# A change to a kernel

A Trainium2 kernel in raw Bass. Each change is traced through the code before it is run; then its result is given, and at the end why.

## The inputs

From the reference program:

~~~python
kernel_name = 'mk_flamingo_gated_d2_seqx_r4_c130c2'
~~~

The reference program's inputs, by name, type and shape:

~~~text
x: float32 [2, 512, 256]
ctx_1024: float32 [2, 1024, 256]
fside_1x1xSxS2_0: float32 [1, 1, 512, 1024]
mask_BxSxS2_bf1: bool [2, 512, 1024]
g_xattn: float32 [2]
g_ffn: float32 [2]
L0_xattn_wq: float32 [256, 256]
L0_xattn_bq: float32 [256]
L0_xattn_wk: float32 [256, 256]
L0_xattn_bk: float32 [256]
L0_xattn_wv: float32 [256, 256]
L0_xattn_bv: float32 [256]
L0_xattn_wo: float32 [256, 256]
L0_xattn_bo: float32 [256]
L0_ffn_ternary_weight: int32 [256, 256]
L0_ffn_bias: float32 [256]
L0_ffn_act_scale: float32 []
L1_xattn_Wq: float32 [1024, 256]
L1_xattn_Wk: float32 [1024, 256]
L1_xattn_Wv: float32 [1024, 256]
L1_xattn_Wp: float32 [256, 1024]
L1_ffn_gate_w: float32 [1024, 256]
L1_ffn_up_w: float32 [1024, 256]
L1_ffn_down_w: float32 [256, 1024]
L1_ffn_s_in: float32 [1]
L1_ffn_s_in_down: float32 [1]
~~~

## The kernel

This version passes the check below. Parts that the changes do not touch are left out, as marked.

~~~python
from contextlib import ExitStack
import concourse.bass as bass
from concourse import mybir
ALU = mybir.AluOpType
ACT = mybir.ActivationFunctionType
AX = mybir.AxisListType
F32 = mybir.dt.float32
F32R = mybir.dt.float32r
BF16 = mybir.dt.bfloat16
FP8 = mybir.dt.float8e4
U8 = mybir.dt.uint8
U32 = mybir.dt.uint32
I32 = mybir.dt.int32
RMAX = bass.bass_isa.ReduceOp.max
P = 128
B, SQ, SK, D = 2, 512, 1024, 256
DC = D // P
NQT = B * SQ // P
NKT = B * SK // P
QT = SQ // P
KC = SK // P
UT = 4
FF = 1024
BLK = 16
SLICE = 512
NSL = 3 * D * FF // (P * SLICE)
SLICE_STEPS = 14
EPS = 1e-5
MASKED = -(2.0 ** 100)
ROUND = 1.5 * 2.0 ** 23
GRID = 1.5 * 2.0 ** 22
QB = 127.0
FP4_MAX, FP8_MAX = 6.0, 448.0
ACC_E4 = 128.0
MIN_E4 = 2.0 ** -9
class Layer:
    def __init__(self, name, groups, heads, qscale, bias, passes):
        self.name, self.groups, self.heads = name, groups, heads
        self.width = w = P // heads
        self.qscale, self.bias, self.passes = qscale, bias, passes
        self.qtiles = UT // heads
        self.qw = self.qtiles * P
        self.units = QT // self.qtiles
        self.tiles = QT * heads
        self.phases = B * groups
        if passes == 2:
            self.q_slots = [(0, 0), (1, w)]
            self.k_slots = [(0, 0, 0), (0, w, 0), (1, 0, 1), (1, w, 1)]
        else:
            self.q_slots = [(0, 0), (0, w), (1, 2 * w), (1, 3 * w)]
            self.k_slots = [(0, 0, 0), (1, w, 0), (0, 2 * w, 0), (1, 3 * w, 0)]
        self.stack_dmas = heads * (len(self.q_slots) + 2 * len(self.k_slots))
        kinds = "first mid last end".split()
        self.steps = {kind: self.plan(kind) for kind in kinds}
        self.order = {kind: [x for after in self.steps[kind] for x in after if x[0] != "PV"]
                      for kind in kinds}
        self.by_dve = self.units
        self.by_act = len(self.order["mid"]) - self.units
    def plan(self, kind):
        if kind == "end":
            return [[("PV", -1, j) for j in range(UT)] + [("Y", -2), ("R", -1)], [("Y", -1)]]
        steps = []
        for t in range(self.tiles):
            u, j = t // UT, t % UT
            after = []
            if j == UT - 1 and self.exists(u - 2, kind):
                after.append(("Y", u - 2))
            if self.exists(u - 1, kind):
                after.append(("PV", u - 1, j))
            if kind != "last":
                v = UT if self.units == 2 else UT + 1
                after += {0: [("K", 0)], 1: [("K", 1)], 2: [("Q", 0)],
                          v: [("V", 0)], self.units * 2 + 1: [("V", 1)]}.get(t, [])
            if j == UT - 1 and self.exists(u - 1, kind):
                after.append(("R", u - 1))
            steps.append(after)
        return steps
    def exists(self, u, kind):
        return u >= 0 or kind != "first"
    def unit(self, g, b, u):
        return (g, b, u) if u >= 0 else (g if b else g - 1, 1 - b, self.units + u)
    def used(self, phase, what=None, kind="mid"):
        n = 0 if what is None else self.order[kind].index(what) + 1
        return 5 + phase * (self.by_act + self.by_dve) - 3 * (kind != "first") - 5 * (kind == "end") + n
    def taken(self, phase, what=None, kind="mid"):
        n = 0 if what is None else sum(x[0] != "Y" for x in self.order[kind][:self.order[kind].index(what) + 1])
        return 5 + phase * self.by_act - (kind != "first") - 5 * (kind == "end") + n
    def given(self, phase, kind="mid"):
        return 1 + phase * self.by_dve - 2 * (kind != "first")
    def projected(self, phase, what):
        if is_static(phase, 0):
            return PROJECTIONS.index(what) + 1
        return self.taken(phase - 1, what, "first" if is_static(phase, 1) else "mid")
    def run(self, eng, phase):
        phase(0, 0, "first")
        phase(0, 1, "mid")
        with eng.Fori(1, self.groups - 1) as g:
            phase(g, 0, "mid")
            phase(g, 1, "mid")
        phase(self.groups - 1, 0, "mid")
        phase(self.groups - 1, 1, "last")
        phase(self.groups, 0, "end")
def is_static(v, n):
    return isinstance(v, int) and v == n
PROJECTIONS = [("K", 0), ("K", 1), ("Q", 0), ("V", 0), ("V", 1)]
L0 = Layer("l0", 4, 4, 0.25, True, 1)
L1 = Layer("l1", 8, 2, 0.0625, False, 2)
def build(nc, x, ctx, fside, mask, gates, w_l0, wo_l0, b_qk, b_v, b_o, w_tern, b_ffn, act_scale,
          w_l1, wo_l1, w_ff, s_in, s_in_down, ident, out):
    ident_in = ident
    with ExitStack() as st:
        def sb(name, shape, dt=F32):
            return st.enter_context(nc.sbuf_tensor(name, shape, dt))
        sems = {}
        def sem(name):
            sems[name] = st.enter_context(nc.semaphore(name))
            return sems[name]
# ... lines 118 to 144 left out
        def ab(name, shape, dt=F32):
            return big.enter_context(nc.sbuf_tensor(name, shape, dt))
# ... lines 147 to 151 left out
        with nc.sbuf_tensor("stage", [P, 6144], F32) as stage:
            pass
        k_stack = ab("k_stack", [P, B, 4, SK], F32R)
        q_stack = ab("q_stack", [P, B, 4, SQ], F32R)
        raw = ab("raw", [P, 3, SQ])
        halves = ab("halves", [P, 2, 3 * SQ], F32R)
        v_sb = ab("v_sb", [P, B, KC, P])
        attn = ab("attn", [P, B, SQ])
        w_in = ab("w_in", [P, 3, DC, P])
        w_out = ab("w_out", [P, D])
        diag = ab("diag", [P, UT * P])
        rsum = ab("rsum", [P, 2 * P])
        den = ab("den", [P, 2, UT])
        rec = ab("rec", [P, 2, UT])
# ... lines 166 to 178 left out
        def pt_tile(L, t, half):
            j = t % UT
            pt = probsT[:, (t // UT) % 2, :].rearrange("p (c h q) -> p c h q", c=KC, h=L.heads)
            at = (j // L.heads) * P
            return pt[:, half * 4:half * 4 + 4, j % L.heads, at:at + P]
        ff = ExitStack()
        def fb(name, shape, dt=F32):
            return ff.enter_context(nc.sbuf_tensor(name, shape, dt))
# ... lines 187 to 201 left out
        ps = [st.enter_context(nc.psum_tensor(n, s, F32)) for n, s in (
            ("ps_s", [P, 2, SK]), ("ps_t", [P, 2, 512]), ("ps_o", [P, 512]), ("ps_j", [P, 512]))]
        ps_s, ps_t, ps_o, ps_j = ps
# ... lines 205 to 207 left out
        G = {n: st.enter_context(nc.semaphore("s_" + n)) for n in names}
        S = {L.name: {n: st.enter_context(nc.semaphore(f"{L.name}_{n}")) for n in (
# ... lines 210 to 227 left out
        def turn_taken(k):
            if k < FF_W:
                return (G["turn_d"], k // 2 + 1) if k % 2 == 0 else (G["turn_a"], k // 2 + 1)
            return G["turn_a"], FF_W // 2 + k - FF_W + 1
        @block.sync
        def _(sp):
            sp.dma_start(ident[:, :], ident_in).then_inc(G["const"], 16)
            sp.dma_start(ctx_raw, ctx.rearrange("b (t p) d -> p (b t) d", p=P)).then_inc(G["ctx"], 16)
            sp.dma_start(x_sb[:, :, :], x.rearrange("b (t p) d -> p (b t) d", p=P)).then_inc(G["x"], 16)
            def weights(L, dst, src, g, what):
                sp.dma_start(dst[:, :], src[bass.ds(g, 1), :, :].rearrange("a p n -> (a p) n")
                             ).then_inc(S[L.name][what], 16)
            weights(L0, w_in, w_l0, 0, "w")
            weights(L0, w_out, wo_l0, 0, "wo")
            sp.dma_start(mask_u8, mask.rearrange("b (t p) k -> p (b t) k", p=P)).then_inc(G["mask"], 16)
            for dst, src in ((tg[:, :], gates.partition_broadcast(P)),
                             (bqk_sb[:, :, :], b_qk), (bv_sb[:, :], b_v),
                             (bo_sb[:, :], b_o.partition_broadcast(P)),
                             (bf_sb[:, :], b_ffn.partition_broadcast(P)),
                             (sc[:, 0:1], act_scale.partition_broadcast(P)),
                             (sc[:, 1:2], s_in.partition_broadcast(P)),
                             (sc[:, 2:3], s_in_down.partition_broadcast(P)),
                             (tern, w_tern.rearrange("(c p) o -> p c o", p=P))):
                sp.dma_start(dst, src).then_inc(G["small"], 16)
            for half in range(2):
                if half:
                    sp.wait_ge(G["wabs"], 1)
                sp.dma_start(w_abs_in, w_ff[:, half * NSL // 2:(half + 1) * NSL // 2, :]
                             ).then_inc(G["wraw"], 16)
            def load_slice(i):
                sp.wait_ge(G["wfp4"], SLICE_STEPS * i + 8)
                sp.dma_start(w_slice[:, :], w_ff[:, bass.ds(i, 1), :].rearrange("p a n -> p (a n)")
                             ).then_inc(G["wslice"], 16)
            def stack(L, b, nxt):
                s, w = S[L.name], L.width
                if not is_static(nxt, 0):
                    sp.wait_ge(s["scores"], L.tiles * (nxt - 1) + 1)
                for part in range(2):
                    cols = slice(part * 512, (part + 1) * 512)
                    sp.wait_ge(s["split"], 3 * nxt + part + 1)
                    for h in range(L.heads):
                        for half, row, k in L.k_slots:
                            sp.dma_start(k_stack[row:row + w, b, h * L.passes + k, cols].bitcast(F32),
                                         halves[h * w:h * w + w, half, cols].bitcast(F32)
                                         ).then_inc(s["stack"], 16)
                sp.wait_ge(s["split"], 3 * nxt + 3)
                for h in range(L.heads):
                    for half, row in L.q_slots:
                        sp.dma_start(q_stack[row:row + w, b, h, :].bitcast(F32),
                                     halves[h * w:h * w + w, half, SK:].bitcast(F32)
                                     ).then_inc(s["stack"], 16)
            def attention(L, src, src_out):
                s = S[L.name]
                def pair(g, slices=False):
                    if slices:
                        load_slice(2 * g - 2)
                    stack(L, 1, 2 * g + 1)
                    if slices:
                        load_slice(2 * g - 1)
                    if not is_static(g, L.groups - 1):
                        kind = "first" if is_static(g, 0) else "mid"
                        sp.wait_ge(s["use"], L.used(2 * g, ("V", 1), kind))
                        weights(L, w_in, src, g + 1, "w")
                    if not is_static(g, 0):
                        sp.wait_ge(s["use"], L.used(2 * g, ("Y", -1)))
                        weights(L, w_out, src_out, g, "wo")
                    if not is_static(g, L.groups - 1):
                        stack(L, 0, 2 * g + 2)
                stack(L, 0, 0)
                if L is L0:
                    sp.wait_ge(G["mb0"], QT)
                    sp.wait_ge(G["mb1"], QT)
                pair(0)
                with sp.Fori(1, L.groups - 1) as g:
                    pair(g, L is L1)
                pair(L.groups - 1)
            attention(L0, w_l0, wo_l0)
            sp.wait_ge(S["l0"]["max"], L0.tiles * L0.phases)
            sp.dma_start(bias_sb[:, :, :], fside.rearrange("a b (t p) k -> p (a b t) k", p=P)
                         ).then_inc(G["fside"], 16)
            sp.wait_ge(S["l0"]["out_d"], L0.by_dve * L0.phases + 1)
            weights(L1, w_in, w_l1, 0, "w")
            weights(L1, w_out, wo_l1, 0, "wo")
            attention(L1, w_l1, wo_l1)
            o = out.rearrange("b (t p) d -> p (b t) d", p=P)
            for i in range(NQT):
                sp.wait_ge(G["final"], i + 1)
                sp.dma_start(o[:, i, :], x_sb[:, i, :]).then_inc(G["out"], 16)
            sp.wait_ge(G["out"], 16 * NQT)
        @block.gpsimd
        def _(pool):
            pool.memset(ones[:, :], 1.0).then_inc(G["ones"], 1)
            pool.wait_ge(G["const"], 16)
            pool.tensor_copy(ident_bf[:, :], ident[:, :]).then_inc(G["identbf"], 1)
            def split(L, nxt, c):
                s = S[L.name]
                cols = slice(c * SQ, (c + 1) * SQ)
                if not is_static(nxt, 0):
                    pool.wait_ge(s["stack"], 16 * L.stack_dmas * nxt)
                pool.wait_ge(s["out_a"], L.projected(nxt, PROJECTIONS[c]))
                pool.tensor_tensor(halves[:, 1, cols], raw[:, c, :], halves[:, 0, cols].bitcast(F32),
                                   ALU.subtract).then_inc(s["split"], 1)
            def spread(L, ph, u, kind):
                s = S[L.name]
                pool.wait_ge(s["rec"], ph * L.units + u + 2)
                if L.exists(u - 1, kind):
                    pool.wait_ge(s["use"], L.used(ph, ("R", u - 1), kind))
                pool.tensor_tensor(
                    diag[:, :].rearrange("p (t n) -> p t n", n=P),
                    ident[:, :].unsqueeze(1).to_broadcast([P, UT, P]),
                    rec[:, u % 2, :].unsqueeze(2).to_broadcast([P, UT, P]), ALU.mult).then_inc(s["diag"], 1)
            def attention(L):
                s = S[L.name]
                pool.sem_inc(s["diag"], 2)
                for c in range(3):
                    split(L, 0, c)
                if L is L0:
                    pool.wait_ge(G["mask"], 16)
                    for t in range(QT, 2 * QT):
                        pool.tensor_scalar(mask_bias[:, t, :], mask_u8[:, t, :], -MASKED, MASKED,
                                           ALU.mult, ALU.add).then_inc(G["mb1"], 1)
                def phase(g, b, kind):
                    ph = 2 * g + b
                    if kind in ("first", "mid"):
                        for c in range(3):
                            split(L, ph + 1, c)
                    if kind != "end":
                        for u in range(L.units):
                            spread(L, ph, u, kind)
                L.run(pool, phase)
# ... lines 358 to 362 left out
        def _(pe):
            def turn(first, n, pieces, dt, wait):
                for i in range(n):
                    k = first + i
# ... lines 367 to 372 left out
                    for q, piece in enumerate(pieces(i)):
                        mm = pe.transpose(bank[:, q * P:(q + 1) * P], piece,
                                          (ident_bf if dt is BF16 else ident)[:, :])
                    mm.then_inc(G["turn"], 1)
            def rows_first(src, per):
                return lambda i: [src[:, 4 * (i % per) + q, (i // per) * P:(i // per + 1) * P]
                                  for q in range(4)]
            def project(L, what, b):
                kind, part = what
                for i in range(4 if kind == "V" else 1):
                    for c in range(DC):
                        if kind == "V":
                            at = b * SK + (part * 4 + i) * P
                            mm = pe.matmul(ps_j[:, i * P:(i + 1) * P], ctxT[:, c, at:at + P],
                                           w_in[:, 2, c, :], start=(c == 0), stop=(c == DC - 1))
                        elif kind == "K":
                            at = b * SK + part * 512
                            mm = pe.matmul(ps_j[:, :], w_in[:, 1, c, :], ctxT[:, c, at:at + 512],
                                           start=(c == 0), stop=(c == DC - 1))
                        else:
                            mm = pe.matmul(ps_j[:, :], w_in[:, 0, c, :],
                                           xnT[:, c, b * SQ:(b + 1) * SQ],
                                           start=(c == 0), stop=(c == DC - 1))
                mm.then_inc(S[L.name]["use"], 1)
            def scores(L, b, t, n):
                s = S[L.name]
                h, qc = t % L.heads, t // L.heads
                if n is not None:
                    pe.wait_ge(s["max"], n - 1)
                for half in range(2):
                    for k in range(L.passes):
                        mm = pe.matmul(ps_s[:, t % 2, half * 512:(half + 1) * 512],
                                       q_stack[:, b, h, qc * P:(qc + 1) * P],
                                       k_stack[:, b, h * L.passes + k, half * 512:(half + 1) * 512],
                                       start=(k == 0), stop=(k == L.passes - 1))
                mm.then_inc(s["scores"], 1)
            def values(L, g, b, u, part):
                s, w, ph = S[L.name], L.width, 2 * g + b
                k = ph * L.units + u
                _, b, own = L.unit(g, b, u)
                if part == 0:
                    pe.wait_ge(s["copied_d"], UT * (k + 1) + 1)
                    pe.wait_ge(s["copied_a"], UT * (k + 1) + 1)
                    pe.wait_ge(s["attn"], k + 1)
                    pe.wait_ge(s["out_a"], L.projected(ph if u >= 0 else ph - 1, ("V", 1)))
                at = (own % 2) * 256
                pt = probsT[:, own % 2, :].rearrange("p (c h q) -> p c h q", c=KC, h=L.heads)
                for c in range(part * KC // UT, (part + 1) * KC // UT):
                    for h in range(L.heads):
                        mm = pe.matmul(ps_o[h * w:(h + 1) * w, at:at + L.qw],
                                       v_sb[:, b, c, h * w:(h + 1) * w], pt[:, c, h, :],
                                       start=(c == 0), stop=(c == KC - 1), skip_group_check=True)
                if part == UT - 1:
                    mm.then_inc(s["pv"], 1)
            def attention(L):
                s = S[L.name]
                pe.sem_inc(s["turned"], 8)
                pe.sem_inc(s["pv"], 2)
                pe.sem_inc(s["scores"], 1)
                pe.wait_ge(s["w"], 16)
                for i, what in enumerate(PROJECTIONS):
                    if i:
                        pe.wait_ge(s["out_a"], i)
                    project(L, what, 0)
                pe.wait_ge(s["stack"], 16 * L.stack_dmas)
                scores(L, 0, 0, None)
                scores(L, 0, 1, None)
                scores(L, 0, 2, 2)
                def phase(g, b, kind):
                    ph = 2 * g + b
                    by_act, by_dve = L.taken(ph, None, kind), L.given(ph, kind)
                    for t, after in enumerate(L.steps[kind]):
                        n = ph * L.tiles + t
                        if kind != "end":
                            if t + 3 < L.tiles:
                                scores(L, b, t + 3, n + 3)
                            elif kind != "last":
                                if t + 3 == L.tiles:
                                    pe.wait_ge(s["stack"], 16 * L.stack_dmas * (ph + 2))
                                scores(L, 1 - b, t + 3 - L.tiles, n + 3)
                            pe.wait_ge(s["probs"], n + 1)
                            for half in range(2):
                                pe.wait_ge(s["copied_a" if half else "copied_d"], n + 1)
                                for c in range(4):
                                    at = (half * 4 + c) * P
                                    mm = pe.transpose(ps_t[:, half, c * P:(c + 1) * P],
                                                      probs[:, t % 4, at:at + P], ident[:, :])
                                mm.then_inc(s["turned"], 1)
                        for what in after:
                            what_kind, u = what[0], what[1]
                            if what_kind == "PV":
                                values(L, g, b, u, what[2])
                                continue
                            group, batch, own = L.unit(g, b, u)
                            if what_kind == "R":
                                pe.wait_ge(s["diag"], ph * L.units + u + 3)
                            elif what_kind == "Y":
                                pe.wait_ge(s["attn"], ph * L.units + u + 2)
                                pe.wait_ge(s["wo"], 16 * (group + 1))
                            elif what == ("K", 0):
                                pe.wait_ge(s["w"], 16 * (g + b + 1))
                            pe.wait_ge(s["out_a"], by_act)
                            pe.wait_ge(s["out_d"], by_dve)
                            if what_kind == "R":
                                w = L.width
                                for h in range(L.heads):
                                    mm = pe.matmul(ps_j[h * w:(h + 1) * w, 0:L.qw], ones[:, 0:w],
                                                   diag[:, h * L.qw:(h + 1) * L.qw],
                                                   start=True, stop=True, skip_group_check=True)
                                mm.then_inc(s["use"], 1)
                            elif what_kind == "Y":
                                for i in range(L.qtiles):
                                    at = own * L.qw + i * P
                                    mm = pe.matmul(ps_j[:, i * D:(i + 1) * D], attn[:, batch, at:at + P],
                                                   w_out[:, :], start=True, stop=True)
                                mm.then_inc(s["use"], 1)
                            else:
                                project(L, what, 1 - b)
                            if what_kind == "Y":
                                by_dve += 1
                            else:
                                by_act += 1
                L.run(pe, phase)
# ... lines 496 to 507 left out
            for i in range(NQT):
                if i >= 2:
                    pe.wait_ge(G["y0_out"], i - 1)
                for c in range(DC):
                    mm = pe.matmul(ps_s[:, i % 2, 0:D], x_intT[:, c, i * P:(i + 1) * P], w_ffn0[:, c, :],
                                   start=(c == 0), stop=(c == DC - 1))
                mm.then_inc(G["y0"], 1)
            turn(L1_X, 4, rows_first(xn, 2), F32, lambda i: pe.wait_ge(G["xn"], 2 * NQT + 4 * (i % 2) + 4))
            pe.wait_ge(*turn_taken(FF_W - 2))
# ... lines 517 to 522 left out
            def weight_pieces(i):
                m, j = i // 4, i % 4
                if m < 2:
                    return [w_in_rows[:, 8 * m + 4 * (j % 2) + q, (j // 2) * P:(j // 2 + 1) * P] for q in range(4)]
                return [w_ff_rows[:, q % 2, (2 * j + q // 2) * P:(2 * j + q // 2 + 1) * P] for q in range(4)]
            pe.wait_ge(S["l1"]["out_d"], L1.by_dve * L1.phases + 1)
            turn(FF_W, 12, weight_pieces, BF16, lambda i: pe.wait_ge(G["wfp4"], SLICE_STEPS * (NSL + 1)))
            def up(i):
                for j in range(2):
                    if i:
                        pe.wait_ge(G["hid" if j else "silu"], i)
                    for half in range(2):
                        for c in range(DC):
                            mm = pe.matmul(ps_s[:, j, half * 512:(half + 1) * 512],
                                           xqT[:, c, i * P:(i + 1) * P],
                                           guT[:, j, c, half * 512:(half + 1) * 512],
                                           start=(c == 0), stop=(c == DC - 1))
                    mm.then_inc(G["up"], 1)
            def down(i):
                pe.wait_ge(G["quant"], 3 + i)
# ... lines 543 to 545 left out
                for c in range(FF // P):
                    mm = pe.transpose(bank[:, c * P:(c + 1) * P], by_ff[:, i % 2, c * P:(c + 1) * P],
                                      ident_bf[:, :])
                mm.then_inc(G["turn"], 1)
                pe.wait_ge(G["hT"], i + 1)
                if i:
                    pe.wait_ge(G["final"], i)
                for c in range(FF // P):
                    mm = pe.matmul(ps_o[:, 0:D], hT[:, i % 2, c, :], dnT[:, c, :],
                                   start=(c == 0), stop=(c == FF // P - 1))
                mm.then_inc(G["down"], 1)
            def turn_x(half):
                turn(FF_X + 2 * half, 2, lambda c: [by_in[:, 4 * half + q, c * P:(c + 1) * P] for q in range(4)],
                     BF16, lambda c: pe.wait_ge(G["quant"], half + 1))
                pe.wait_ge(*turn_taken(FF_X + 2 * half + 1))
# ... lines 561 to 568 left out
        def _(act):
            def turn_out(first, n, dst):
                for i in range(n):
                    k = first + i
                    if turn_taken(k)[0] is G["turn_a"]:
                        act.wait_ge(G["turn"], k + 1)
                        o, bank = dst(i, ps_t[:, k % 2, :])
                        act.activation(o, bank, ACT.Copy).then_inc(G["turn_a"], 1)
            def attention(L):
                s = S[L.name]
                def exp(t, n, unit, wait):
                    act.wait_ge(s["max"], n + 1)
                    if wait:
                        act.wait_ge(s["rec"], unit)
                    j = t % UT
                    j = (j % L.heads) * L.qtiles + j // L.heads
                    act.activation(probs[:, t % 4, :], probs[:, t % 4, :], ACT.Exp, scale=-1.0,
                                   bias=negmax[:, t % 4:t % 4 + 1],
                                   accum_out=den[:, (t // UT) % 2, j:j + 1]).then_inc(s["probs"], 1)
                def take(what, g, b, nxt):
                    kind, part = what
                    if kind == "V":
                        if not is_static(nxt, 0):
                            act.wait_ge(s["pv"], 2 + L.units * (nxt - 1))
                        act.activation(v_sb[:, b, 4 * part:4 * part + 4, :],
                                       ps_j[:, :].rearrange("p (c n) -> p c n", n=P),
                                       ACT.Copy).then_inc(s["out_a"], 1)
                    else:
                        c = PROJECTIONS.index(what)
                        if not is_static(nxt, 0):
                            act.wait_ge(s["split"], 3 * (nxt - 1) + c + 1)
                            act.wait_ge(s["stack"], 16 * L.stack_dmas * nxt)
                        act.nop(nofuse=True)
                        bias = bqk_sb[:, 0 if kind == "Q" else 1, bass.ds(g, 1)] if L.bias else 0.0
                        scale = L.qscale if kind == "Q" else 1.0
                        act.activation(halves[:, 0, c * SQ:(c + 1) * SQ], ps_j[:, :], ACT.Identity,
                                       bias=bias, scale=scale)
                        act.activation(raw[:, c, :], ps_j[:, :], ACT.Identity, bias=bias,
                                       scale=scale).then_inc(s["out_a"], 1)
                act.sem_inc(s["copied_a"], 1)
                for i, what in enumerate(PROJECTIONS):
                    act.wait_ge(s["use"], i + 1)
                    take(what, 0, 0, 0)
                exp(0, 0, 0, False)
                exp(1, 1, 0, False)
                def take_sums(k, use):
                    act.wait_ge(s["use"], use)
                    act.wait_ge(s["attn"], k + 1)
                    act.activation(rsum[:, 0:L.qw], ps_j[:, 0:L.qw], ACT.Copy).then_inc(s["out_a"], 1)
                def phase(g, b, kind):
                    ph = 2 * g + b
                    if kind == "end":
                        take_sums(ph * L.units - 2, L.used(ph, None, kind))
                        take_sums(ph * L.units - 1, L.used(ph, ("R", -1), kind))
                        return
                    for t in range(L.tiles):
                        n = ph * L.tiles + t
                        if t + 2 < L.tiles:
                            exp(t + 2, n + 2, ph * L.units + (t + 2) // UT, (t + 2) % UT == 0)
                        elif kind != "last":
                            exp(t + 2 - L.tiles, n + 2, (ph + 1) * L.units, t + 2 == L.tiles)
                        if t == 0 and kind != "first":
                            take_sums(ph * L.units - 2, L.used(ph, None, kind))
                        for what in L.steps[kind][t - 1] if t else []:
                            if what[0] == "R":
                                take_sums(ph * L.units + what[1], L.used(ph, what, kind))
                            elif what[0] in ("K", "Q", "V"):
                                act.wait_ge(s["use"], L.used(ph, what, kind))
                                take(what, g + b, 1 - b, ph + 1)
                        act.wait_ge(s["turned"], 8 + 2 * n + 2)
                        act.wait_ge(s["pv"], ph * L.units + t // UT + 1)
                        act.activation(pt_tile(L, t, 1), ps_t[:, 1, :].rearrange("p (c q) -> p c q", q=P),
                                       ACT.Copy).then_inc(s["copied_a"], 1)
                L.run(act, phase)
            def layernorm():
                act.wait_ge(G["var"], ln[0] + 1)
                act.activation(rstd[:, 1, :], rstd[:, 0, :], ACT.Sqrt).then_inc(G["sd"], 1)
                ln[0] += 1
# ... lines 647 to 661 left out
            def weight_out(i, bank):
                m, j = i // 4, i % 4
                bank = bank.bitcast(BF16)[:, 0:512]
                if m < 2:
                    return guT[:, m, j // 2, (j % 2) * 512:(j % 2 + 1) * 512], bank
                return dnT[:, 2 * j:2 * j + 2, :].rearrange("p c n -> p (c n)"), bank
            turn_out(FF_W, 12, weight_out)
            def silu(i):
                act.wait_ge(G["up"], 2 * i + 1)
                if i >= 2:
                    act.wait_ge(G["hid"], i - 1)
                act.activation(sig[:, i % 2, :], ps_s[:, 0, :], ACT.Silu,
                               scale=gsc[:, 3, 0:1]).then_inc(G["silu"], 1)
# ... lines 675 to 688 left out
        def _(dve):
            count = [0]
            def then(ins):
                count[0] += 1
                ins.then_inc(G["dve"], 1)
                dve.wait_ge(G["dve"], count[0])
            def turn_out(first, n, dst):
                for i in range(n):
                    k = first + i
                    if turn_taken(k)[0] is G["turn_d"]:
                        dve.wait_ge(G["turn"], k + 1)
                        o, bank = dst(i, ps_t[:, k % 2, :])
                        dve.tensor_copy(o, bank).then_inc(G["turn_d"], 1)
# ... lines 702 to 738 left out
            def quantise(i, step):
# ... lines 740 to 749 left out
                def blocks(v):
                    return v.rearrange("p (b e) -> p b e", e=BLK)
                def spread(v):
                    return v.unsqueeze(2).to_broadcast([P, SLICE // BLK, BLK])
                if step == 0:
                    ins = dve.tensor_reduce(r[0], blocks(w_slice[:, :]), AX.X, ALU.max,
                                            apply_absolute_value=True)
                elif step == 1:
                    ins = dve.tensor_scalar(r[1], r[0], scales6[:, bass.ds(i, 1)], FP8_MAX, ALU.mult, ALU.min)
                elif step == 2:
                    dve.tensor_scalar(lo, r[1], ACC_E4, None, ALU.min, saturate=False)
                    ins = dve.tensor_scalar(hi, r[1], ACC_E4, 0.5, ALU.max, ALU.mult, saturate=False)
                elif step == 3:
                    ins = dve.scalar_tensor_tensor(out=r[2], in0=hi, scalar=2.0, in1=lo,
                                                   op0=ALU.mult, op1=ALU.add)
                elif step == 4:
                    dve.tensor_scalar(r[3], r[2], -ACC_E4, None, ALU.add)
                    ins = dve.tensor_scalar(r[4], r[2], -ACC_E4, MIN_E4, ALU.add, ALU.max)
                elif step == 5:
                    ins = dve.reciprocal(r[5], r[4])
                elif step == 6:
                    ins = dve.tensor_scalar(r[5], r[5], scales_up[:, bass.ds(i, 1)], None, ALU.mult)
                elif step == 7:
                    ins = dve.tensor_tensor(blocks(a), blocks(w_slice[:, :]), spread(r[5]), ALU.mult)
                elif step == 8:
                    ins = dve.tensor_scalar(m.bitcast(U32), a.bitcast(U32), 0x7F800000, None, ALU.bitwise_and)
                elif step == 9:
                    ins = dve.tensor_scalar(m, m, 1.0, None, ALU.max)
                elif step == 10:
                    ins = dve.scalar_tensor_tensor(out=t, in0=m, scalar=GRID, in1=a, op0=ALU.mult, op1=ALU.add)
                elif step == 11:
                    ins = dve.scalar_tensor_tensor(out=t, in0=m, scalar=-GRID, in1=t, op0=ALU.mult, op1=ALU.add)
                elif step == 12:
                    ins = dve.tensor_scalar(t, t, FP4_MAX, -FP4_MAX, ALU.min, ALU.max)
                else:
                    ins = dve.tensor_tensor(blocks(w_fp4[:, bass.ds(i, 1), :].rearrange("p a n -> p (a n)")),
                                            blocks(t), spread(r[3]), ALU.mult)
                ins.then_inc(G["wfp4"], 1)
            def attention(L, gate):
                s = S[L.name]
                for name in ("rec", "copied_d", "attn", "out_d"):
                    dve.sem_inc(s[name], 1)
                def maxima(b, t, n):
                    dve.wait_ge(s["scores"], n + 2)
                    dve.wait_ge(s["turned"], 8 + 2 * (n - 3))
                    dve.nop(nofuse=True)
                    qc = t // L.heads
                    bias = mask_bias[:, b * QT + qc, :] if L is L0 else bias_sb[:, qc, :]
                    dve.tensor_tensor_reduce(out=probs[:, t % 4, :], in0=ps_s[:, t % 2, :], in1=bias,
                                             scale=-1.0, scalar=3.0e38, op0=ALU.add, op1=ALU.min,
                                             accum_out=negmax[:, t % 4:t % 4 + 1]).then_inc(s["max"], 1)
                def sums(ph, u, n):
                    dve.wait_ge(s["probs"], n + 1)
                    dve.wait_ge(s["diag"], ph * L.units + u + 1)
                    dve.reciprocal(rec[:, u % 2, :], den[:, u % 2, :]).then_inc(s["rec"], 1)
                def normalise(g, b, u, taken):
                    k = (2 * g + b) * L.units + u
                    group, batch, own = L.unit(g, b, u)
                    dve.wait_ge(s["pv"], k + 3)
                    dve.wait_ge(s["out_a"], taken)
                    dst = attn[:, batch, own * L.qw:(own + 1) * L.qw]
                    at = (own % 2) * 256
                    ins = dve.tensor_tensor(dst, ps_o[:, at:at + L.qw], rsum[:, 0:L.qw], ALU.mult)
                    if L.bias:
                        ins.then_inc(s["norm"], 1)
                        dve.wait_ge(s["norm"], k + 1)
                        ins = dve.tensor_scalar(dst, dst, bv_sb[:, bass.ds(group, 1)], None, ALU.add)
                    ins.then_inc(s["attn"], 1)
                def residual(g, b, u, kind):
                    ph = 2 * g + b
                    _, batch, own = L.unit(g, b, u)
                    dve.wait_ge(s["use"], L.used(ph, ("Y", u), kind))
                    dve.wait_ge(s["out_d"], L.by_dve * ph + u + 1)
                    for i in range(L.qtiles):
                        xt = x_sb[:, batch * QT + own * L.qtiles + i, :]
                        ins = dve.scalar_tensor_tensor(out=xt, in0=ps_j[:, i * D:(i + 1) * D], scalar=gate,
                                                       in1=xt, op0=ALU.mult, op1=ALU.add)
                    ins.then_inc(s["out_d"], 1)
                maxima(0, 0, 0)
                maxima(0, 1, 1)
                def phase(g, b, kind):
                    ph = 2 * g + b
                    if kind == "end":
                        normalise(g, b, -2, L.taken(ph, None, kind))
                        residual(g, b, -2, kind)
                        normalise(g, b, -1, L.taken(ph, ("R", -1), kind))
                        residual(g, b, -1, kind)
                        return
                    weights = L is L1 and not isinstance(g, int)
                    for t, after in enumerate(L.steps[kind]):
                        n, u, j = ph * L.tiles + t, t // UT, t % UT
                        if t + 2 < L.tiles:
                            maxima(b, t + 2, n + 2)
                        elif kind != "last":
                            maxima(1 - b, t + 2 - L.tiles, n + 2)
                        if weights:
                            quantise(ph - 2, 2 * t)
                        dve.wait_ge(s["turned"], 8 + 2 * n + 1)
                        dve.wait_ge(s["pv"], ph * L.units + u + 1)
                        dve.tensor_copy(pt_tile(L, t, 0), ps_t[:, 0, :].rearrange("p (c q) -> p c q", q=P)
                                        ).then_inc(s["copied_d"], 1)
                        if j == 0 and L.exists(u - 2, kind):
                            taken = L.taken(ph, ("R", u - 2), kind) if u else L.taken(ph, None, kind)
                            normalise(g, b, u - 2, taken)
                        if j == UT - 1:
                            sums(ph, u, n)
                        for what in after:
                            if what[0] == "Y":
                                residual(g, b, what[1], kind)
                        if weights:
                            quantise(ph - 2, 2 * t + 1)
                L.run(dve, phase)
                dve.wait_ge(s["out_d"], L.by_dve * L.phases + 1)
            dve.wait_ge(G["x"], 16)
            layernorm()
# ... lines 865 to 892 left out
            dve.tensor_scalar(sc[:, 10:11], sc[:, 8:9], 3.0e38, None, ALU.min)
            dve.wait_ge(G["xn"], 2 * NQT - 0 if False else 2 * NQT)
            dve.memset(x_int, 0.0)
            then(dve.tensor_scalar(x_rnd, xn, sc[:, 9:10], ROUND, ALU.mult, ALU.add))
# ... lines 897 to 902 left out
            for i in range(NQT):
                dve.wait_ge(G["y0"], i + 1)
                ins = dve.scalar_tensor_tensor(out=y_tmp[:, i % 2, :], in0=ps_s[:, i % 2, 0:D],
                                               scalar=sc[:, 10:11], in1=bf_sb[:, :],
                                               op0=ALU.mult, op1=ALU.add)
                ins.then_inc(G["y0_out"], 1)
                dve.wait_ge(G["y0_out"], i + 1)
                ins = dve.scalar_tensor_tensor(out=x_sb[:, i, :], in0=y_tmp[:, i % 2, :], scalar=tg[:, 2:3],
# ... lines 911 to 917 left out
            layernorm()
            def fp4(src, n, scale6, scale_up, dst):
                nb = n // BLK
                def blocks(v):
                    return v.rearrange("p (b e) -> p b e", e=BLK)
                def spread(v):
                    return v.unsqueeze(2).to_broadcast([P, nb, BLK])
# ... lines 925 to 950 left out
            def residual(i):
                dve.wait_ge(G["down"], i + 1)
                dve.scalar_tensor_tensor(out=x_sb[:, i, :], in0=ps_o[:, 0:D], scalar=sc[:, 11:12],
                                         in1=x_sb[:, i, :], op0=ALU.mult, op1=ALU.add
                                         ).then_inc(G["final"], 1)
# ... lines 956 to 969 left out
def kernel(**inputs):
# ... lines 971 to 973 left out
    v = {k: np.asarray(a) for k, a in inputs.items()}
    def rows_in(w, groups, heads):
        width = P // heads
        d = w.shape[0] // (groups * heads)
        out = np.zeros((groups, heads, width) + w.shape[1:], w.dtype)
        out[:, :, :d] = w.reshape((groups, heads, d) + w.shape[1:])
        return out.reshape((groups, P) + w.shape[1:])
    def in_weights(ws, L):
        g = [rows_in(w, L.groups, L.heads).transpose(0, 2, 1).reshape(L.groups, DC, P, P) for w in ws]
        return np.ascontiguousarray(np.stack(g, 1).transpose(0, 3, 1, 2, 4)).reshape(L.groups, P, -1)
    def rows_by_partition(w):
        return w.reshape(-1, P, w.shape[1]).transpose(1, 0, 2).reshape(P, -1, SLICE)
# ... lines 986 to 1008 left out
    for name in list(arrays):
        arrays[name + "_dram"] = a = np.ascontiguousarray(arrays.pop(name))
        args[name] = nc.dram_tensor(name + "_dram", a.shape, mybir.dt.from_np(a.dtype), kind="ExternalInput").ap()
    out = nc.dram_tensor("out", v["x"].shape, F32, kind="ExternalOutput").ap()
# ... lines 1013 to 1016 left out
~~~

## The check

Each version is built for the chip and then run in the instruction-level simulator with its race detector on. The run must end, and the outputs must be finite and agree with the reference within bounds. A version can fail by a data race, a semaphore race, a deadlock, NaN or inf, wrong values, a read of memory that it has not written, or a refusal by the build. The simulator fills memory that was never written with NaN and refuses most reads of bytes that still belong to an earlier tile.

## Change 1, to the kernel above

~~~diff
--- before.py
+++ after.py
@@ -49,7 +49,7 @@
         else:
             self.q_slots = [(0, 0), (0, w), (1, 2 * w), (1, 3 * w)]
             self.k_slots = [(0, 0, 0), (1, w, 0), (0, 2 * w, 0), (1, 3 * w, 0)]
-        self.stack_dmas = heads * (len(self.q_slots) + 2 * len(self.k_slots))
+        self.stack_dmas = heads * (len(self.q_slots) + len(self.k_slots))
         kinds = "first mid last end".split()
         self.steps = {kind: self.plan(kind) for kind in kinds}
         self.order = {kind: [x for after in self.steps[kind] for x in after if x[0] != "PV"]
@@ -262,14 +262,12 @@
                 s, w = S[L.name], L.width
                 if not is_static(nxt, 0):
                     sp.wait_ge(s["scores"], L.tiles * (nxt - 1) + 1)
-                for part in range(2):
-                    cols = slice(part * 512, (part + 1) * 512)
-                    sp.wait_ge(s["split"], 3 * nxt + part + 1)
-                    for h in range(L.heads):
-                        for half, row, k in L.k_slots:
-                            sp.dma_start(k_stack[row:row + w, b, h * L.passes + k, cols].bitcast(F32),
-                                         halves[h * w:h * w + w, half, cols].bitcast(F32)
-                                         ).then_inc(s["stack"], 16)
+                sp.wait_ge(s["split"], 3 * nxt + 2)
+                for h in range(L.heads):
+                    for half, row, k in L.k_slots:
+                        sp.dma_start(k_stack[row:row + w, b, h * L.passes + k, :].bitcast(F32),
+                                     halves[h * w:h * w + w, half, 0:SK].bitcast(F32)
+                                     ).then_inc(s["stack"], 16)
                 sp.wait_ge(s["split"], 3 * nxt + 3)
                 for h in range(L.heads):
                     for half, row in L.q_slots:
@@ -284,13 +282,14 @@
                     stack(L, 1, 2 * g + 1)
                     if slices:
                         load_slice(2 * g - 1)
-                    if not is_static(g, L.groups - 1):
-                        kind = "first" if is_static(g, 0) else "mid"
-                        sp.wait_ge(s["use"], L.used(2 * g, ("V", 1), kind))
-                        weights(L, w_in, src, g + 1, "w")
-                    if not is_static(g, 0):
-                        sp.wait_ge(s["use"], L.used(2 * g, ("Y", -1)))
-                        weights(L, w_out, src_out, g, "wo")
+                    for load in (("w", "wo") if L is L1 else ("wo", "w")):
+                        if load == "w" and not is_static(g, L.groups - 1):
+                            kind = "first" if is_static(g, 0) else "mid"
+                            sp.wait_ge(s["use"], L.used(2 * g, ("V", 1), kind))
+                            weights(L, w_in, src, g + 1, "w")
+                        if load == "wo" and not is_static(g, 0):
+                            sp.wait_ge(s["use"], L.used(2 * g, ("Y", -1)))
+                            weights(L, w_out, src_out, g, "wo")
                     if not is_static(g, L.groups - 1):
                         stack(L, 0, 2 * g + 2)
                 stack(L, 0, 0)
@@ -467,7 +466,7 @@
                             if what_kind == "R":
                                 pe.wait_ge(s["diag"], ph * L.units + u + 3)
                             elif what_kind == "Y":
-                                pe.wait_ge(s["attn"], ph * L.units + u + 2)
+                                pe.wait_ge(s["attn"], ph * L.units + u + 3)
                                 pe.wait_ge(s["wo"], 16 * (group + 1))
                             elif what == ("K", 0):
                                 pe.wait_ge(s["w"], 16 * (g + b + 1))
@@ -613,7 +612,7 @@
                 exp(1, 1, 0, False)
                 def take_sums(k, use):
                     act.wait_ge(s["use"], use)
-                    act.wait_ge(s["attn"], k + 1)
+                    act.wait_ge(s["attn"], k + 2)
                     act.activation(rsum[:, 0:L.qw], ps_j[:, 0:L.qw], ACT.Copy).then_inc(s["out_a"], 1)
                 def phase(g, b, kind):
                     ph = 2 * g + b
@@ -787,7 +786,7 @@
                 ins.then_inc(G["wfp4"], 1)
             def attention(L, gate):
                 s = S[L.name]
-                for name in ("rec", "copied_d", "attn", "out_d"):
+                for name in ("rec", "copied_d", "attn", "attn", "out_d"):
                     dve.sem_inc(s[name], 1)
                 def maxima(b, t, n):
                     dve.wait_ge(s["scores"], n + 2)
~~~

### Trace

1. Hunks in order.
   - `stack_dmas` becomes `heads * (len(q_slots) + len(k_slots))`, which feeds every wait on `s["stack"]`.
   - `stack`: two half-width `k_stack` copies per slot become one full-width copy, after `split >= 3*nxt + 2`.
   - `pair`: L0 issues `wo` before `w`, and L1 keeps `w` first. This touches `w_in`, `w_out` and the waits on `use`.
   - PE "Y": the wait on `attn` goes from `+ 2` to `+ 3`.
   - ACT `take_sums`: the wait on `attn` goes from `k + 1` to `k + 2`.
   - DVE `attention`: `attn` is seeded with 2 instead of 1.
   - Not in the diff: `pe.wait_ge(s["attn"], k + 1)` in `values`, which guards `ps_o`.

2. Does the new `stack_dmas` equal the DMAs issued? L0 has 1 pass, 4 heads, 4 q slots and 4 k slots. The loops issue 4*4 + 4*4 = 32, and the formula gives 4*(4+4) = 32. L1 has 2 heads with `q_slots` of 2 and `k_slots` of 4. The loops issue 2*4 + 2*2 = 12, and the formula gives 2*(2+4) = 12. The waits are `16 * L.stack_dmas * nxt` on Pool and ACT, `16 * L.stack_dmas` before the first scores, and `* (ph + 2)` later on PE. Each asks for the complete count of a whole batch. The Trainium skill's DMA page warns that a partial count does not say which bytes landed when several DMAs share a semaphore. Here batch nxt+1 cannot add to the count early, since its `split` waits come after Pool's wait for the full batch nxt. The counts agree.

3. Are the merged copies in bounds, and is their source written? The source is `halves[..., half, 0:SK]`, that is 1024 of 1536 columns; the destination is the whole SK axis of `k_stack`. Columns 0:1024 of half 1 come from `split` c = 0 and 1, each incrementing `split`, so `3*nxt + 2` covers both. Half 0 is written by ACT before `out_a`, on which `split` waits through `L.projected`. On nxt = 0 the value is 2, on nxt = 1 it is 5, and on L0's last nxt = 7 it is 23. Overwriting `k_stack` still waits on `scores >= L.tiles*(nxt-1) + 1`, unchanged. Rows are 4 KiB, with few descriptors. Both the bytes and their writers are accounted for.

4. Can the reordered weight loads block or overwrite live weights? In L0 (4 units, 16 tiles), Y(-1) is planned at t = 7 and V1 at t = 9, so `wo` then `w` follows the plan. In L1 (2 units, 8 tiles), V1 is at t = 5 and Y(-1) at t = 7, so `w` then `wo` follows it. Each load keeps its own `use` wait. For g = 0 only `w` runs; for the last g only `wo` runs. PE asks for `wo` at `16*(group+1)` and `w` at `16*(g+b+1)`, still one load per group. No cycle appears.

5. Which `attn` waits are compensated? Let k number the units across phases. `normalise(k)` increments once, so after it `attn` was k + 2 and is now k + 3.
   - "Y" for unit k waited on k + 2 and now waits on k + 3: normalise(k) is done in both.
   - `take_sums(k)` waited on k + 1 and now waits on k + 2: normalise(k-1) is done in both, so `rsum` is not overwritten while read.
   - `values(k)` keeps k + 1. This formerly meant normalise(k-1) done; it now means only normalise(k-2) done.

   The net effect is one loosened wait.

6. Does the loosened wait still protect the bytes of `ps_o`? Unit k writes columns `at = (own % 2) * 256`. L0 uses 128 columns at 0 or 256; L1 uses 256 at 0 or 256. Unit k-2 used the same half, and normalise(k-2) is still awaited. By bytes there is no overlap, and the `start=True` bit clearing falls after unit k-1's group has closed, since PE finishes its matmuls in program order. The values themselves stay right on this reasoning.

7. Does it still protect the bank? `ps_o` is `[P, 512]` in F32: 2048 bytes per partition, exactly one bank. Both halves lie in that bank, and `values` writes all four quadrants while `normalise` reads all 128 partitions. The Trainium skill's PSUM page states that a TensorE write and a VectorE read of one bank and quadrant collide even at disjoint columns, and that the guard must be by bank.

8. Could another wait order normalise(k-1) against values(k)? Take L0, phase 0, k = 1.
   - On PE, values(1) part 0 sits at t = 8, after the transposes of t = 8. It waits on `copied_d >= 4*2 + 1 = 9`. With seed 1, that means copies 0 to 7. It waits on `copied_a >= 9` likewise, on `attn >= 2`, now met by the seed alone, and on `out_a >= L.projected(0, ("V", 1)) = 5`, the initial projections.
   - On DVE, at t = 8 the copy `pt_tile(L, 8, 0)` comes first, then `j == 0` runs `normalise(g, b, 0, taken)`. It reads `ps_o[:, 0:128]` after `pv >= 3` and after ACT's `take_sums(0)`.

   The copies 0 to 7 precede this read, so `copied_d >= 9` does not order it. R(0) is issued by PE at t = 7 and precedes values(1), but it waits on nothing that follows normalise(0). Y(0) at t = 11 does wait for it, but only after parts 0 to 2 have been issued at t = 8 to 10.

9. Might progress elsewhere close it? At t = 9, PE waits on `copied_d >= n + 1 = 10`, which is copy 8; that still precedes normalise(0) on DVE. At t = 10 it needs copy 9, which follows normalise(0) in DVE order, but parts 0 and 1 have already written columns 256:384. In the other direction, normalise(0) waits on `pv >= 3`, met by values(0), so it does not wait for values(1). Nothing orders the pair in either direction.

10. Is the overlap likely in time as well? PE's t = 8 transposes release DVE's copy of 512 elements, and normalise follows. Meanwhile PE goes straight on to eight part-0 matmuls and part 1 in the next step. The windows are close, and this recurs at each unit. In L1, k = 1 at phase 1's t = 0 reads its unit through `u - 1 = -1`, with normalise(-2) on DVE in the same step: the same pattern.

11. Other hazards: the double `sem_inc` on `attn` is issued by DVE itself, in order, before any normalise, and only lifts the count. No deadlock arises, since seeds and thresholds of "Y" and `take_sums` moved together. Partly hidden helpers such as `turn` and `quantise` are not touched by the diff.

12. Weighing: steps 2 to 4 close. Step 5 isolates one uncompensated wait; steps 7 to 9 show PE writing the `ps_o` bank while DVE may read it, with no order. The data halves are disjoint, so wrong values are not the first expectation. The forecast is a PSUM bank conflict reported as a data race, first at values(1) against normalise(0) in L0.

Verdict before the run: it fails with a data race (chance of passing: 10 in 100).

### Result

The version failed with a data race.

~~~text
PsumBankConflict: PSUM bank conflict (core 0): DVE READ(ps_o) and the earlier PE WRITE(ps_o) both use PSUM bank 6, partitions 0-31, and nothing orders them: the earlier instruction is PE instruction #221 and engine DVE is only synchronized with PE instructions through #212.
Prior Instruction I-1189 :  PE Matmult out=[dt.float32@ps_o_set+256:[[512, 32], [1, 128]]] in=[dt.float32@probsT_set+4608:[[8192, 128], [1, 128]], dt.float32@v_sb_set+128:[[2048, 128], [1, 32]]] start_tensor_calc=False stop_tensor_calc=False tile_size=(128, 32) tile_position=(0, 0) 
Current Instruction I-7673 : DVE TensorTensor wait:S[l0_out_a]>=10 out=[dt.float32@attn_set:[[1024, 128], [1, 128]]] in=[dt.float32@ps_o_set:[[512, 128], [1, 128]], dt.float32@rsum_set:[[256, 128], [1, 128]]] op=AluOpType.mult  update:S[l0_norm]++1
~~~

## Trying a fix

Step 8 found it: I-1189 writes `ps_o` from column 256 for `values(1)`, c = 1, while I-7673 reads columns 0:128 for `normalise(0)`, both in bank 6. DVE has synchronized through PE #212, not #221. The uncompensated `attn` wait of step 5 needs `k + 2`.

~~~diff
--- before.py
+++ after.py
@@ -413,5 +413,5 @@
                     pe.wait_ge(s["copied_d"], UT * (k + 1) + 1)
                     pe.wait_ge(s["copied_a"], UT * (k + 1) + 1)
-                    pe.wait_ge(s["attn"], k + 1)
+                    pe.wait_ge(s["attn"], k + 2)
                     pe.wait_ge(s["out_a"], L.projected(ph if u >= 0 else ph - 1, ("V", 1)))
                 at = (own % 2) * 256
~~~

With a seed of 2, `k + 2` is met only after `normalise(k-1)`, so `values(k)` cannot enter the bank during that read, in either layer. Seed and all three printed `attn` waits now move by one together, so this order equals the one before the change and adds no deadlock. The remaining risk is a second fault in the merged stack copies or the reordered L0 loads; steps 2 to 4 find none. Chance of passing: 94 in 100.

The patched version passed the check.

The pass confirms that `k + 2` cures the fault; the patched version was not run on a chip. It restores the earlier order and adds none beyond it. Merged copies and reordered loads passed together, and no run tested either alone. Taking back the second seed, with the other two thresholds, would also serve.

## Why change 1 failed

The rule is the PSUM page's in the Trainium skill: engines must be ordered per bank and quadrant, disjoint columns included. Before the change, the single seed made `k + 1` in `values` mean that normalise(k-1) was done, and that protected the bank. On a chip an overlap in time raises `PSUM_COLLISION` and can corrupt the read; this was not run.

The trace in hindsight. The forecast was right. Step 5 decided it, by finding `k + 1` in `values` uncompensated; steps 7 to 9 turned that into the bank conflict, and step 12 named the very pair. Step 6's "The values themselves stay right on this reasoning" covers bytes and accumulation bits only, and does not hold for a chip, where a collision can corrupt the read. Step 10's "The windows are close" is an estimate of timing that the verdict does not need. The patched version passed, so no second fault showed behind the first, which agrees with the closing of steps 2 to 4.

To carry over. When a change alters a semaphore's seed, list every wait on that semaphore, including those the diff does not show, and recompute which event each one now means. For a wait that guards PSUM, test it by bank and quadrant, even where the columns are disjoint.
